# A change to a kernel

A Trainium2 kernel in raw Bass. Each change is traced through the code before it is run; then its result is given, and at the end why.

## The inputs

The reference program's inputs, by name, type and shape:

~~~text
r_dense_x: float32 [512, 128]
ids: int32 [512, 26]
tbl_0: float32 [1250, 128]
tbl_1: float32 [1000, 128]
tbl_2: float32 [1250, 128]
tbl_3: float32 [125000, 128]
tbl_4: float32 [12500, 128]
tbl_5: float32 [12500, 128]
tbl_6: float32 [12500, 128]
tbl_7: float32 [1250, 128]
tbl_8: float32 [1000, 128]
tbl_9: float32 [1000, 128]
tbl_10: float32 [1000, 128]
tbl_11: float32 [1250, 128]
tbl_12: float32 [12500, 128]
tbl_13: float32 [12500, 128]
tbl_14: float32 [12500, 128]
tbl_15: float32 [12500, 128]
tbl_16: float32 [1250, 128]
tbl_17: float32 [12500, 128]
tbl_18: float32 [1000, 128]
tbl_19: float32 [1000, 128]
tbl_20: float32 [1000, 128]
tbl_21: float32 [1250, 128]
tbl_22: float32 [1000, 128]
tbl_23: float32 [1250, 128]
tbl_24: float32 [1250, 128]
tbl_25: float32 [1000, 128]
W_top1: float32 [479, 512]
b_top1: float32 [512]
W_top2: float32 [512, 256]
b_top2: float32 [256]
W_top3: float32 [256, 1]
~~~

## The kernel

This version passes the check below.

~~~python
from contextlib import ExitStack
import concourse.bass as bass
from concourse import mybir
F32 = mybir.dt.float32
I32 = mybir.dt.int32
U32 = mybir.dt.uint32
F32R = mybir.dt.float32r
HIGH_BITS = 0xFFFFF000
ALU = mybir.AluOpType
ACT = mybir.ActivationFunctionType
P = 128
BATCH = 512
TILES = BATCH // P
FEATURES = 26
DIM = 128
SLOTS = FEATURES + 1
N1, N2 = 512, 256
C1, C2 = N1 // P, N2 // P
ONEHOT = [1, 8, 9, 10, 18, 19]
ROWS = 1000
RP = 125
RC = ROWS // RP
K = len(ONEHOT)
GATHERED = [f for f in range(FEATURES) if f not in ONEHOT]
SLOT_OF = ONEHOT + GATHERED + [FEATURES]
GROUP = 4
GROUPS = -(-(SLOTS - K) // GROUP)
PAIR = 2
BATCHES = -(-K // 2)
WHOLE = 3
SPLIT = [*range(WHOLE, K), *range(WHOLE)]
S = 4
R = P // S
FP = 32
QUADS = 4
RQ = R // QUADS
J = 4
NI = -(-SLOTS // J)
RECT = [2 * i * (i - 1) for i in range(NI + 1)]
PLACES = RECT[NI] + (J - 1) * NI
BANK = 512
def pair_places():
    for g in range(SLOTS):
        i, j = divmod(g, J)
        for f in range(g):
            place = RECT[i] + f if f < J * i else RECT[NI] + (J - 1) * i + f - J * i
            yield place, j, f, g
def dlrm_tower(nc, dense, ids, onehot_ids, tables, w1_pairs, w1_dense, b1, w2, b2, w3, out):
    with ExitStack() as ctx:
        def sb(name, shape, dt=F32):
            return ctx.enter_context(nc.sbuf_tensor(name, shape, dt))
        def sem(name):
            return ctx.enter_context(nc.semaphore(name))
        ones = sb("ones", [P, P])
        ident = sb("ident", [P, P])
        row_id = sb("row_id", [P, RC])
        raw = [sb(f"raw{i}", [RP, RC * DIM]) for i in range(WHOLE + 2)]
        raw = [raw[k if k < WHOLE else WHOLE + k % 2] for k in range(K)]
        upper = [sb(f"upper{i}", [RP, RC * DIM]) for i in range(2)]
        table_hi = [sb(f"table_hi{k}", [RP, RC * DIM], F32R) for k in range(K)]
        table_lo = [sb(f"table_lo{k}", [RP, RC * DIM], F32R) for k in range(K)]
        w1p_sb = sb("w1p_sb", [PLACES, J, N1])
        w1d_sb = sb("w1d_sb", [DIM, N1])
        w2_sb = sb("w2_sb", [P, C1, N2])
        w3_sb = sb("w3_sb", [P, C2])
        b1_sb = sb("b1_sb", [P, C1])
        b2_sb = sb("b2_sb", [P, C2])
        ids_sb = sb("ids_sb", [P, TILES, FEATURES], I32)
        id_rows = sb("id_rows", [RP, K, TILES * P], I32)
        onehot = [sb(f"onehot{b}", [RP, 2, RC, PAIR * P], F32R) for b in range(2)]
        dense_sb = sb("dense_sb", [P, TILES, DIM])
        x = [sb(f"x{b}", [P, FEATURES - K, DIM]) for b in range(2)]
        xt = [sb(f"xt{b}", [P, P, FP]) for b in range(2)]
        ahead = sb("ahead", [P, P, 2])
        dense_t = sb("dense_t", [P, S, R])
        gram = sb("gram", [P, SLOTS, R])
        pairs = sb("pairs", [P, S, PLACES])
        zt = sb("zt", [PLACES, S, J, R])
        h1 = sb("h1", [P, C1, P])
        h2 = sb("h2", [P, C2, P])
        y_row = sb("y_row", [1, BATCH])
        bank_t = [ctx.enter_context(nc.psum_tensor(f"bank_t{i}", [P, BANK], F32)) for i in range(2)]
        bank_g = [ctx.enter_context(nc.psum_tensor(f"bank_g{i}", [P, 2, BANK], F32)) for i in range(2)]
        bank_m = [ctx.enter_context(nc.psum_tensor(f"bank_m{i}", [P, BANK], F32)) for i in range(2)]
        dense_loaded = sem("dense_loaded")
        ids_loaded = sem("ids_loaded")
        table_loaded = [sem(f"table_loaded{k}") for k in range(K)]
        upper_ready = sem("upper_ready")
        hi_ready = sem("hi_ready")
        lo_ready = sem("lo_ready")
        weights_loaded = sem("weights_loaded")
        landed = [{s: sem(f"landed{b}_{s}") for s in range(K, FEATURES)} for b in range(2)]
        ones_ready = sem("ones_ready")
        const_ready = sem("const_ready")
        pads_ready = sem("pads_ready")
        id_rows_loaded = [sem(f"id_rows_loaded{i}") for i in range(3)]
        onehot_ready = sem("onehot_ready")
        looked_up = sem("looked_up")
        embedded = sem("embedded")
        ahead_moved = sem("ahead_moved")
        group_ready = sem("group_ready")
        dense_moved = sem("dense_moved")
        xt_dve, xt_act = sem("xt_dve"), sem("xt_act")
        gram_ready = sem("gram_ready")
        gram_half_ready = sem("gram_half_ready")
        gram_dve, gram_act = sem("gram_dve"), sem("gram_act")
        fold_ready = sem("fold_ready")
        pairs_dve, pairs_act = sem("pairs_dve"), sem("pairs_act")
        zt_ready = sem("zt_ready")
        zt_dve, zt_act = sem("zt_dve"), sem("zt_act")
        h1_ready = sem("h1_ready")
        h1_dve, h1_act = sem("h1_dve"), sem("h1_act")
        h2_ready = sem("h2_ready")
        h2_dve, h2_act = sem("h2_dve"), sem("h2_act")
        y_ready = sem("y_ready")
        y_done = sem("y_done")
        stored = sem("stored")
        ids_tiles = ids.rearrange("(p t) f -> p t f", t=TILES)
        dense_tiles = dense.rearrange("(p t) d -> p t d", t=TILES)
        def group_slots(g):
            return range(K + GROUP * g, min(K + GROUP * g + GROUP, SLOTS))
        def early_groups(t):
            return (0, 2, 2, GROUPS)[t]
        def group_bank(t, g):
            if g < early_groups(t):
                return (bank_t[g % 2] if g < 5 else bank_m[1])[:, :]
            return (bank_g[0][:, 0, :], bank_g[0][:, 1, :], bank_g[1][:, 0, :], bank_g[1][:, 1, :],
                    bank_m[1][:, :], bank_t[0][:, :])[g]
        def dve_groups(t):
            return range(4, 5) if t == 0 else range(0, GROUPS, 2)
        def groups_moved(t):
            by_dve = sum(len(dve_groups(i)) for i in range(t + 1))
            return by_dve, GROUPS * (t + 1) - by_dve
        def groups_after(k):
            first = 0 if k == 0 else groups_after(k - 1).stop
            return range(first, GROUPS if k == K - 1 else max(first, min(GROUPS, (0, 0, 1, 2, 3, 3, 5, 5)[k + 1])))
        def id_rows_part(u, k):
            return 2 if u else 0 if k < 2 else 1
        def batch_tables(b):
            return range(2 * b, min(2 * b + 2, K))
        split_place = {k: n for n, k in enumerate(SPLIT)}
        batches = [(u, b) for u in range(TILES // PAIR) for b in range(BATCHES)]
        batch_of = {ub: n for n, ub in enumerate(batches)}
        def load_id_rows(eng, u, ks):
            rows = onehot_ids[ks[0]:ks[-1] + 1, u * PAIR * P:(u + 1) * PAIR * P]
            eng.dma_start(id_rows[:, ks[0]:ks[-1] + 1, u * PAIR * P:(u + 1) * PAIR * P],
                          bass.AP(rows.tensor, rows.offset, [[0, RP], *[list(d) for d in rows.ap]])
                          ).then_inc(id_rows_loaded[id_rows_part(u, ks[0])], 16)
        block = ctx.enter_context(nc.Block())
        @block.sync
        def _(sp):
            sp.dma_start(ids_sb[:, :, :], ids_tiles).then_inc(ids_loaded, 16)
            for k, f in enumerate(ONEHOT):
                if k == 1:
                    load_id_rows(sp, 0, range(2, K))
                if k >= WHOLE + 2:
                    sp.wait_ge(lo_ready, split_place[k - 2] + 1)
                sp.dma_start(raw[k][:, :], tables[f].rearrange("(p c) d -> p (c d)", c=RC)).then_inc(table_loaded[k], 16)
            sp.dma_start(w1p_sb[:, :, :], w1_pairs).then_inc(weights_loaded, 16)
            sp.dma_start(w1d_sb[:, :], w1_dense).then_inc(weights_loaded, 16)
            sp.dma_start(w2_sb[:, :, :], w2.rearrange("(c p) n -> p c n", p=P)).then_inc(weights_loaded, 16)
            sp.dma_start(w3_sb[:, :], w3).then_inc(weights_loaded, 16)
            sp.dma_start(b1_sb[:, :], b1).then_inc(weights_loaded, 16)
            sp.dma_start(b2_sb[:, :], b2).then_inc(weights_loaded, 16)
            load_id_rows(sp, 1, range(K))
            sp.wait_ge(y_done, TILES)
            sp.dma_start(out.rearrange("b o -> o b"), y_row[:, :]).then_inc(stored, 16)
            sp.wait_ge(stored, 16)
        @block.gpsimd
        def _(pool):
            pool.iota(row_id[:, :], [[1, RC]], base=0, channel_multiplier=RC,
                      allow_small_or_imprecise_dtypes=True).then_inc(const_ready, 1)
            pool.wait_ge(ones_ready, 1)
            pool.affine_select(out=ident[:, :], in_=ones[:, :], compare_op=ALU.is_equal, fill=0.0, base=0,
                               pattern=[[-1, P]], channel_multiplier=1).then_inc(const_ready, 1)
            pool.wait_ge(ids_loaded, 16)
            for t in range(TILES):
                for g in range(GROUPS):
                    if t >= 2:
                        pool.wait_ge(group_ready, GROUPS * (t - 2) + g + 1)
                    for s in group_slots(g):
                        if s < FEATURES:
                            f = SLOT_OF[s]
                            pool.indirect_dma_start(
                                x[t % 2][:, s - K, :], None, tables[f][:, :],
                                bass.IndirectOffsetOnAxis(ap=ids_sb[:, t, f:f + 1], axis=0)).then_inc(landed[t % 2][s], 16)
        @block.tensor
        def _(pe):
            def look_up(u, k):
                b = k // 2
                n = batch_of[u, b]
                out = bank_t[n % 2][:, (k % 2) * PAIR * P:(k % 2 + 1) * PAIR * P]
                if (u, k) != (0, 0):
                    pe.wait_ge(onehot_ready, RC * (K * u + (k if (u, b) == (0, 0) else batch_tables(b)[-1]) + 1))
                if k == batch_tables(b)[0] and n >= 2:
                    pe.wait_ge(embedded, n - 1)
                if k == batch_tables(b)[0] and u == 1 and b > 0:
                    pe.wait_ge(xt_dve, groups_moved(1)[0])
                    pe.wait_ge(xt_act, groups_moved(1)[1])
                if u == 0 and k < WHOLE:
                    pe.wait_ge(table_loaded[k], 16)
                    for c in range(RC):
                        if k == 0:
                            pe.wait_ge(onehot_ready, c + 1)
                        mm = pe.matmul(out, raw[k][:, c * DIM:(c + 1) * DIM],
                                       onehot[n % 2].bitcast(F32)[:, k % 2, c, :], start=(c == 0), stop=(c == RC - 1))
                else:
                    if k >= WHOLE:
                        pe.wait_ge(hi_ready, split_place[k] + 1)
                    pe.wait_ge(lo_ready, split_place[k] + 1)
                    for c in range(RC):
                        for part, table in enumerate((table_hi, table_lo)):
                            mm = pe.matmul(out, table[k][:, c * DIM:(c + 1) * DIM], onehot[n % 2][:, k % 2, c, :],
                                           start=(c == 0 and part == 0), stop=(c == RC - 1 and part == 1))
                if k == batch_tables(b)[-1]:
                    mm.then_inc(looked_up, 1)
            def turn_group(t, g):
                if (t, g) == (1, 1):
                    pe.wait_ge(embedded, BATCHES + 1)
                if t == 2 and g < early_groups(t):
                    pe.wait_ge(embedded, 2 * BATCHES - 1 + g)
                if 2 <= g < min(5, early_groups(t)):
                    pe.wait_ge((xt_dve, xt_act)[g % 2], groups_moved(t - 1)[g % 2] + g // 2)
                if t in (1, 2) and g == 5:
                    pe.wait_ge(xt_dve, groups_moved(t - 1)[0] + 1)
                if t == 0 and g == 5:
                    pe.wait_ge(embedded, BATCHES)
                for n, s in enumerate(group_slots(g)):
                    if s < FEATURES:
                        pe.wait_ge(landed[t % 2][s], 16 * (t // 2) + 16)
                        rows = x[t % 2][:, s - K, :]
                    else:
                        pe.wait_ge(dense_loaded, 16)
                        rows = dense_sb[:, t, :]
                    mm = pe.transpose(group_bank(t, g)[:, n * P:(n + 1) * P], rows, ident[:, :])
                mm.then_inc(group_ready, 1)
            def grams(t):
                pe.wait_ge(xt_dve, groups_moved(t)[0])
                pe.wait_ge(xt_act, groups_moved(t)[1])
                pe.wait_ge(embedded, BATCHES * (t // PAIR + 1))
                if t == 3:
                    pe.wait_ge(ahead_moved, 1)
                for q in range(QUADS):
                    if q >= 2:
                        if t + 1 == TILES:
                            pe.wait_ge(gram_dve, t + q - 1)
                        pe.wait_ge(gram_act, QUADS * t + q - 1)
                    for n in range(RQ):
                        p0 = S * (q * RQ + n)
                        at = SLOTS * S * (n % GROUP)
                        mm = pe.matmul(bank_g[q % 2][0:FP * (S - 1) + SLOTS, n // GROUP, at:at + SLOTS * S],
                                       xt[t % 2].rearrange("d p f -> d (p f)")[:, FP * p0:FP * (p0 + S - 1) + SLOTS],
                                       xt[t % 2][:, p0:p0 + S, 0:SLOTS], start=True, stop=True)
                        if q == QUADS - 1 and n == GROUP - 1:
                            mm.then_inc(gram_half_ready, 1)
                    mm.then_inc(gram_ready, 1)
            def fold(t):
                pe.wait_ge(gram_dve, t + QUADS if t == TILES - 1 else t + 1)
                pe.wait_ge(gram_act, QUADS * t + QUADS)
                for i in range(NI):
                    g0, g1 = J * i, min(J * i + J, SLOTS)
                    mm = pe.transpose(bank_g[0][0:(g1 - g0) * R, i // GROUP, (i % GROUP) * P:(i % GROUP + 1) * P],
                                      gram[:, g0:g1, :], ident[:, :])
                    if i % GROUP == GROUP - 1 or i == NI - 1:
                        mm.then_inc(fold_ready, 1)
            def turn_pairs(t):
                pe.wait_ge(pairs_dve, t + 1)
                pe.wait_ge(pairs_act, t + 1)
                for s in range(S):
                    mm = pe.transpose(bank_g[1][0:PLACES, s // 2, (s % 2) * P:(s % 2 + 1) * P],
                                      pairs[:, s, :], ident[:, :])
                    if s % 2 == 1:
                        mm.then_inc(zt_ready, 1)
            def layer_1_dense(t, chunks):
                if t == 0:
                    pe.wait_ge(weights_loaded, 16 * 6)
                pe.wait_ge(dense_moved, t + 1)
                for n in chunks:
                    pe.matmul(bank_m[n // 2][:, (n % 2) * P:(n % 2 + 1) * P], w1d_sb[:, n * P:(n + 1) * P],
                              dense_t[:, :, :], start=(n % 2 == 0), stop=False, skip_group_check=True)
            def early_chunks(t):
                return (0, 0, 1, 2)[t]
            def layer_1_pairs(t):
                pe.wait_ge(zt_dve, t + 1)
                pe.wait_ge(zt_act, t + 1)
                for n in range(C1):
                    for j in range(J):
                        mm = pe.matmul(bank_m[n // 2][:, (n % 2) * P:(n % 2 + 1) * P], w1p_sb[:, j, n * P:(n + 1) * P],
                                       zt[:, :, j, :], start=False, stop=(j == J - 1), skip_group_check=True)
                    if n % 2 == 1:
                        mm.then_inc(h1_ready, 1)
            def layer_2(t):
                for n, m in ((0, 0), (0, 1), (1, 0), (1, 1), (2, 0), (3, 0), (2, 1), (3, 1)):
                    if (n, m) == (0, 0):
                        pe.wait_ge(h1_dve, t + 1)
                    if (n, m) == (2, 0):
                        pe.wait_ge(h1_act, t + 1)
                    mm = pe.matmul(bank_g[0][:, m, 0:P], w2_sb[:, n, m * P:(m + 1) * P], h1[:, n, :],
                                   start=(n == 0), stop=(n == C1 - 1))
                    if n == C1 - 1:
                        mm.then_inc(h2_ready, 1)
            def layer_3(t):
                for m in range(C2):
                    pe.wait_ge((h2_dve, h2_act)[m], t + 1)
                    mm = pe.matmul(bank_m[0][0:1, 0:P], w3_sb[:, m:m + 1], h2[:, m, :], start=(m == 0), stop=(m == C2 - 1))
                mm.then_inc(y_ready, 1)
            pe.wait_ge(const_ready, 2)
            pe.wait_ge(pads_ready, 4)
            for k in range(K):
                look_up(0, k)
                for g in groups_after(k):
                    turn_group(0, g)
            for t in range(TILES):
                grams(t)
                if t < 2:
                    look_up(1, 2 * t)
                if t == 2:
                    turn_group(3, 0)
                fold(t)
                if t < 2:
                    look_up(1, 2 * t + 1)
                if t == 2:
                    turn_group(3, 1)
                layer_1_dense(t, range(early_chunks(t)))
                turn_pairs(t)
                if t == 1:
                    look_up(1, 4)
                layer_1_dense(t, range(early_chunks(t), C1))
                layer_1_pairs(t)
                if t == 1:
                    for k in range(5, K):
                        look_up(1, k)
                if t < 2:
                    turn_group(t + 1, 0)
                if t == 2:
                    turn_group(3, 2)
                layer_2(t)
                if t < 2:
                    for g in range(1, GROUPS):
                        turn_group(t + 1, g)
                if t == 2:
                    for g in range(3, GROUPS):
                        turn_group(3, g)
                layer_3(t)
        def move_group(eng, eng_copy, done, t, g):
            slots = group_slots(g)
            n = len(slots)
            eng.wait_ge(group_ready, GROUPS * t + g + 1)
            move = eng_copy(xt[t % 2][:, :, slots[0]:slots[0] + n],
                            group_bank(t, g)[:, 0:n * P].rearrange("d (s p) -> d p s", p=P))
            move.then_inc(done, 1)
            if FEATURES in slots:
                eng_copy(dense_t[:, :, :],
                         group_bank(t, g)[:, (n - 1) * P:n * P].rearrange("d (r s) -> d s r", s=S)).then_inc(dense_moved, 1)
        def move_gram(eng_copy, q, s, banks=range(2)):
            rows = slice(FP * s, FP * s + SLOTS)
            src = bank_g[q % 2][rows, banks[0]:banks[-1] + 1, 0:GROUP * S * SLOTS].rearrange("f b (r s g) -> f b r s g", r=GROUP, s=S)
            r0 = q * RQ + GROUP * banks[0]
            dst = gram[rows, :, r0:r0 + GROUP * len(banks)].rearrange("f g (b r) -> f b r g", b=len(banks))
            return eng_copy(dst, src[:, :, :, s, :])
        def move_last_grams(eng, eng_copy, t, quadrants):
            for bank, ready, count in ((0, gram_half_ready, t + 1), (1, gram_ready, QUADS * t + QUADS)):
                eng.wait_ge(ready, count)
                for s in quadrants:
                    last = move_gram(eng_copy, QUADS - 1, s, range(bank, bank + 1))
            return last
        def dve_takes_part(t, q):
            return q == QUADS - 1 or t == TILES - 1
        def move_pairs(eng_copy, b):
            i0, i1 = GROUP * b, min(GROUP * b + GROUP, NI)
            for i in range(max(i0, 1), i1):
                np_ = (min(J * i + J, SLOTS) - J * i) * R
                src = bank_g[0][0:np_, b, (i - i0) * P:(i - i0 + 1) * P].rearrange("p (s f) -> p s f", s=S)
                eng_copy(pairs[0:np_, :, RECT[i]:RECT[i + 1]], src[:, :, 0:J * i])
            for j in range(1, J):
                n = (i1 if J * (i1 - 1) + j < SLOTS else i1 - 1) - i0
                rows = slice(R * j, R * j + R)
                src = bank_g[0][rows, b, 0:BANK].rearrange("p (i s f) -> p i s f", i=GROUP, s=S)
                dst = pairs[rows, :, RECT[NI]:].rearrange("p s (i f) -> p i s f", f=J - 1)
                last = eng_copy(dst[:, i0:i0 + n, :, 0:j], diagonal(bank_g[0], rows, b, J * i0, n, j))
            return last
        def diagonal(bank, rows, b, start, n, width):
            flat = bank[rows, b, :]
            ap = bass.AP(flat.tensor, flat.offset + start, [list(flat.ap[0]), [P + J, n], [FP, S], [1, width]])
            return ap
        @block.vector
        def _(dve):
            def copy(o, i):
                return dve.tensor_copy(o, i)
            def make_onehots(u, ks):
                n, i = batch_of[u, ks[0] // 2], ks[0] % 2
                dve.wait_ge(id_rows_loaded[id_rows_part(u, ks[0])], 16)
                if n >= 2:
                    dve.wait_ge(looked_up, n - 1)
                for c in range(RC):
                    dve.tensor_scalar(onehot[n % 2][:, i:i + len(ks), c, :],
                                      id_rows[:, ks[0]:ks[0] + len(ks), u * PAIR * P:(u + 1) * PAIR * P],
                                      row_id[0:RP, c:c + 1], None, ALU.is_equal).then_inc(onehot_ready, len(ks))
            def split_table(k):
                n = split_place[k]
                dve.wait_ge(table_loaded[k], 16)
                if 2 <= n < K - WHOLE + 2:
                    dve.wait_ge(hi_ready, n - 1)
                dve.tensor_scalar(upper[n % 2].bitcast(U32)[:, :], raw[k].bitcast(U32)[:, :], HIGH_BITS, None,
                                  ALU.bitwise_and).then_inc(upper_ready, 1)
                dve.wait_ge(upper_ready, n + 1)
                if k < WHOLE:
                    dve.tensor_copy(table_hi[k][:, :], upper[n % 2][:, :])
                dve.tensor_tensor(table_lo[k][:, :], raw[k][:, :], upper[n % 2][:, :], ALU.subtract).then_inc(lo_ready, 1)
            dve.memset(ones[:, :], 1.0).then_inc(ones_ready, 1)
            for b in range(2):
                dve.memset(xt[b][:, :, SLOTS:], 0.0).then_inc(pads_ready, 1)
            dve.memset(pairs[:, :, :], 0.0).then_inc(pads_ready, 1)
            dve.memset(gram[:, :, :], 0.0).then_inc(pads_ready, 1)
            dve.wait_ge(const_ready, 1)
            for k in batch_tables(0):
                make_onehots(0, [k])
            for b in range(1, BATCHES):
                for i, k in enumerate(batch_tables(b)):
                    if i == 1:
                        make_onehots(0, batch_tables(b))
                    if k >= WHOLE:
                        split_table(k)
            for t in range(TILES):
                if t == 0:
                    for k in range(WHOLE):
                        if k == WHOLE - 1:
                            for g in dve_groups(0):
                                move_group(dve, copy, xt_dve, 0, g)
                        split_table(k)
                    make_onehots(1, batch_tables(0))
                if t == 1:
                    for b in range(1, BATCHES):
                        make_onehots(1, batch_tables(b))
                for q in range(QUADS - 1):
                    if dve_takes_part(t, q):
                        dve.wait_ge(gram_ready, QUADS * t + q + 1)
                        move_gram(copy, q, 0)
                        move_gram(copy, q, 1).then_inc(gram_dve, 1)
                move_last_grams(dve, copy, t, range(2)).then_inc(gram_dve, 1)
                if t == 1:
                    dve.wait_ge(embedded, BATCHES + 1)
                    dve.tensor_copy(xt[1][:, :, 0:2], ahead[:, :, :]).then_inc(ahead_moved, 1)
                if t == 2:
                    move_group(dve, copy, xt_dve, t + 1, 0)
                dve.wait_ge(fold_ready, 2 * t + 1)
                move_pairs(copy, 0).then_inc(pairs_dve, 1)
                dve.wait_ge(zt_ready, 2 * t + 1)
                dve.tensor_copy(zt[:, 0:2, :, :], bank_g[1][0:PLACES, 0, 0:2 * P]).then_inc(zt_dve, 1)
                if t == 0:
                    dve.wait_ge(weights_loaded, 16 * 6)
                dve.wait_ge(h1_ready, 2 * t + 1)
                for n in range(2):
                    last = dve.tensor_scalar(h1[:, n, :], bank_m[0][:, n * P:(n + 1) * P], b1_sb[:, n:n + 1], 0.0,
                                             ALU.add, ALU.max)
                last.then_inc(h1_dve, 1)
                if t < 3:
                    move_group(dve, copy, xt_dve, t + 1, 2 if t == 2 else 0)
                dve.wait_ge(h2_ready, 2 * t + 1)
                dve.tensor_scalar(h2[:, 0, :], bank_g[0][:, 0, 0:P], b2_sb[:, 0:1], 0.0, ALU.add, ALU.max).then_inc(h2_dve, 1)
                for g in (range(2, GROUPS, 2) if t < 2 else range(4, GROUPS, 2) if t == 2 else ()):
                    move_group(dve, copy, xt_dve, t + 1, g)
                dve.wait_ge(y_ready, t + 1)
                dve.tensor_copy(y_row.rearrange("o (r s t) -> o t s r", s=S, t=TILES)[:, t, :, :],
                                bank_m[0][0:1, 0:P].rearrange("o (s r) -> o s r", s=S)).then_inc(y_done, 1)
        @block.scalar
        def _(act):
            def copy(o, i):
                return act.copy(o, i)
            def move_look_ups(u, b):
                n, ks = batch_of[u, b], batch_tables(b)
                act.wait_ge(looked_up, n + 1)
                for i in range(PAIR):
                    src = bank_t[n % 2][:, 0:len(ks) * PAIR * P].rearrange("d (k i p) -> d i p k", i=PAIR, p=P)
                    to = ahead if (u, b, i) == (1, 0, 1) else xt[i][:, :, ks[0]:ks[0] + len(ks)]
                    last = act.copy(to[:, :, :], src[:, i, :, :])
                last.then_inc(embedded, 1)
            def copy_upper(n):
                act.wait_ge(upper_ready, n + 1)
                act.copy(table_hi[SPLIT[n]][:, :], upper[n % 2][:, :]).then_inc(hi_ready, 1)
            load_id_rows(act, 0, batch_tables(0))
            act.dma_start(dense_sb[:, :, :], dense_tiles).then_inc(dense_loaded, 16)
            act.wait_ge(pads_ready, 4)
            copy_upper(0)
            for k in range(K):
                if 1 <= k < K - WHOLE:
                    copy_upper(k)
                if k == batch_tables(k // 2)[-1]:
                    move_look_ups(0, k // 2)
                for g in groups_after(k):
                    if g not in dve_groups(0):
                        move_group(act, copy, xt_act, 0, g)
            act.wait_ge(weights_loaded, 16 * 6)
            for t in range(TILES):
                for q in range(QUADS - 1):
                    act.wait_ge(gram_ready, QUADS * t + q + 1)
                    for s in (range(2, S) if dve_takes_part(t, q) else range(S)):
                        last = move_gram(copy, q, s)
                    last.then_inc(gram_act, 1)
                move_last_grams(act, copy, t, range(2, S)).then_inc(gram_act, 1)
                act.wait_ge(fold_ready, 2 * t + 2)
                move_pairs(copy, 1).then_inc(pairs_act, 1)
                act.wait_ge(zt_ready, 2 * t + 2)
                act.copy(zt[:, 2:4, :, :], bank_g[1][0:PLACES, 1, 0:2 * P]).then_inc(zt_act, 1)
                if t == 2:
                    move_group(act, copy, xt_act, t + 1, 1)
                if t < 2:
                    move_look_ups(1, t)
                act.wait_ge(h1_ready, 2 * t + 2)
                for n in range(2, 4):
                    last = act.activation(h1[:, n, :], bank_m[1][:, (n - 2) * P:(n - 1) * P], ACT.Relu, bias=b1_sb[:, n:n + 1])
                last.then_inc(h1_act, 1)
                if t == 1:
                    move_look_ups(1, 2)
                act.wait_ge(h2_ready, 2 * t + 2)
                act.activation(h2[:, 1, :], bank_g[0][:, 1, 0:P], ACT.Relu, bias=b2_sb[:, 1:2]).then_inc(h2_act, 1)
                for g in (range(1, GROUPS, 2) if t < 2 else range(3, GROUPS, 2) if t == 2 else ()):
                    move_group(act, copy, xt_act, t + 1, g)
def kernel(**inputs):
    import numpy as np
    import concourse.bacc as bacc
    from concourse.bass_utils import run_bass_kernel_spmd
    w1 = np.asarray(inputs["W_top1"])
    n_pairs = SLOTS * (SLOTS - 1) // 2
    w1_pairs = np.zeros((PLACES, J, N1), w1.dtype)
    for place, j, f, g in pair_places():
        a, b = sorted((SLOT_OF[f], SLOT_OF[g]))
        w1_pairs[place, j] = w1[a * SLOTS - a * (a + 1) // 2 + b - a - 1]
    data = {
        "dense": np.asarray(inputs["r_dense_x"]),
        "ids": np.asarray(inputs["ids"]),
        "onehot_ids": np.asarray(inputs["ids"])[:, ONEHOT].T.reshape(K, P, TILES).transpose(0, 2, 1).reshape(K, TILES * P),
        "w1_pairs": w1_pairs,
        "w1_dense": w1[n_pairs:],
        "b1": np.asarray(inputs["b_top1"]).reshape(C1, P).T,
        "w2": np.asarray(inputs["W_top2"]),
        "b2": np.asarray(inputs["b_top2"]).reshape(C2, P).T,
        "w3": np.asarray(inputs["W_top3"]).reshape(C2, P).T,
    }
    for f in range(FEATURES):
        data[f"table_{f}"] = np.asarray(inputs[f"tbl_{f}"])
    nc = bacc.Bacc("TRN2", target_bir_lowering=False, num_devices=1)
    arrays, aps = {}, {}
    for name, a in data.items():
        arrays[f"in_{name}"] = np.ascontiguousarray(a)
        aps[name] = nc.dram_tensor(f"in_{name}", a.shape, mybir.dt.from_np(a.dtype), kind="ExternalInput").ap()
    out = nc.dram_tensor("out_y", (BATCH, 1), F32, kind="ExternalOutput").ap()
    dlrm_tower(nc, aps["dense"], aps["ids"], aps["onehot_ids"], [aps[f"table_{f}"] for f in range(FEATURES)], aps["w1_pairs"],
               aps["w1_dense"], aps["b1"], aps["w2"], aps["b2"], aps["w3"], out)
    r = run_bass_kernel_spmd(nc, [arrays], core_ids=[0])
    return r.results[0]["out_y"]
~~~

## The check

Each version is built for the chip and then run in the instruction-level simulator with its race detector on. The run must end, and the outputs must be finite and agree with the reference within bounds. A version can fail by a data race, a semaphore race, a deadlock, NaN or inf, wrong values, a read of memory that it has not written, or a refusal by the build. The simulator fills memory that was never written with NaN and refuses most reads of bytes that still belong to an earlier tile.

## Change 1, to the kernel above

~~~diff
--- before.py
+++ after.py
@@ -102,7 +102,6 @@
         dense_moved = sem("dense_moved")
         xt_dve, xt_act = sem("xt_dve"), sem("xt_act")
         gram_ready = sem("gram_ready")
-        gram_half_ready = sem("gram_half_ready")
         gram_dve, gram_act = sem("gram_dve"), sem("gram_act")
         fold_ready = sem("fold_ready")
         pairs_dve, pairs_act = sem("pairs_dve"), sem("pairs_act")
@@ -197,6 +196,7 @@
                 if k == batch_tables(b)[0] and u == 1 and b > 0:
                     pe.wait_ge(xt_dve, groups_moved(1)[0])
                     pe.wait_ge(xt_act, groups_moved(1)[1])
+                    pe.wait_ge(dense_moved, 2)
                 if u == 0 and k < WHOLE:
                     pe.wait_ge(table_loaded[k], 16)
                     for c in range(RC):
@@ -225,6 +225,8 @@
                     pe.wait_ge(xt_dve, groups_moved(t - 1)[0] + 1)
                 if t == 0 and g == 5:
                     pe.wait_ge(embedded, BATCHES)
+                if (t, g) == (3, 0):
+                    pe.wait_ge(dense_moved, 3)
                 for n, s in enumerate(group_slots(g)):
                     if s < FEATURES:
                         pe.wait_ge(landed[t % 2][s], 16 * (t // 2) + 16)
@@ -241,22 +243,15 @@
                 if t == 3:
                     pe.wait_ge(ahead_moved, 1)
                 for q in range(QUADS):
-                    if q >= 2:
-                        if t + 1 == TILES:
-                            pe.wait_ge(gram_dve, t + q - 1)
-                        pe.wait_ge(gram_act, QUADS * t + q - 1)
-                    for n in range(RQ):
-                        p0 = S * (q * RQ + n)
-                        at = SLOTS * S * (n % GROUP)
-                        mm = pe.matmul(bank_g[q % 2][0:FP * (S - 1) + SLOTS, n // GROUP, at:at + SLOTS * S],
-                                       xt[t % 2].rearrange("d p f -> d (p f)")[:, FP * p0:FP * (p0 + S - 1) + SLOTS],
-                                       xt[t % 2][:, p0:p0 + S, 0:SLOTS], start=True, stop=True)
-                        if q == QUADS - 1 and n == GROUP - 1:
-                            mm.then_inc(gram_half_ready, 1)
+                    for r in range(RQ):
+                        for a in range(S):
+                            p = S * (q * RQ + r) + a
+                            mm = pe.matmul(bank_g[q // 2][FP * a:FP * a + FP, q % 2, SLOTS * r:SLOTS * (r + 1)],
+                                           xt[t % 2][:, p, :], xt[t % 2][:, p, 0:SLOTS], start=True, stop=True)
                     mm.then_inc(gram_ready, 1)
             def fold(t):
-                pe.wait_ge(gram_dve, t + QUADS if t == TILES - 1 else t + 1)
-                pe.wait_ge(gram_act, QUADS * t + QUADS)
+                pe.wait_ge(gram_dve, QUADS // 2 * (t + 1))
+                pe.wait_ge(gram_act, QUADS // 2 * (t + 1))
                 for i in range(NI):
                     g0, g1 = J * i, min(J * i + J, SLOTS)
                     mm = pe.transpose(bank_g[0][0:(g1 - g0) * R, i // GROUP, (i % GROUP) * P:(i % GROUP + 1) * P],
@@ -305,7 +300,7 @@
                     mm = pe.matmul(bank_m[0][0:1, 0:P], w3_sb[:, m:m + 1], h2[:, m, :], start=(m == 0), stop=(m == C2 - 1))
                 mm.then_inc(y_ready, 1)
             pe.wait_ge(const_ready, 2)
-            pe.wait_ge(pads_ready, 4)
+            pe.wait_ge(pads_ready, 3)
             for k in range(K):
                 look_up(0, k)
                 for g in groups_after(k):
@@ -352,20 +347,10 @@
             if FEATURES in slots:
                 eng_copy(dense_t[:, :, :],
                          group_bank(t, g)[:, (n - 1) * P:n * P].rearrange("d (r s) -> d s r", s=S)).then_inc(dense_moved, 1)
-        def move_gram(eng_copy, q, s, banks=range(2)):
-            rows = slice(FP * s, FP * s + SLOTS)
-            src = bank_g[q % 2][rows, banks[0]:banks[-1] + 1, 0:GROUP * S * SLOTS].rearrange("f b (r s g) -> f b r s g", r=GROUP, s=S)
-            r0 = q * RQ + GROUP * banks[0]
-            dst = gram[rows, :, r0:r0 + GROUP * len(banks)].rearrange("f g (b r) -> f b r g", b=len(banks))
-            return eng_copy(dst, src[:, :, :, s, :])
-        def move_last_grams(eng, eng_copy, t, quadrants):
-            for bank, ready, count in ((0, gram_half_ready, t + 1), (1, gram_ready, QUADS * t + QUADS)):
-                eng.wait_ge(ready, count)
-                for s in quadrants:
-                    last = move_gram(eng_copy, QUADS - 1, s, range(bank, bank + 1))
-            return last
-        def dve_takes_part(t, q):
-            return q == QUADS - 1 or t == TILES - 1
+        def move_gram(eng, eng_copy, done, t, q):
+            eng.wait_ge(gram_ready, QUADS * t + q + 1)
+            src = bank_g[q // 2][:, q % 2, 0:SLOTS * RQ].rearrange("p (r g) -> p g r", g=SLOTS)
+            eng_copy(gram[:, :, RQ * q:RQ * (q + 1)], src).then_inc(done, 1)
         def move_pairs(eng_copy, b):
             i0, i1 = GROUP * b, min(GROUP * b + GROUP, NI)
             for i in range(max(i0, 1), i1):
@@ -411,7 +396,6 @@
             for b in range(2):
                 dve.memset(xt[b][:, :, SLOTS:], 0.0).then_inc(pads_ready, 1)
             dve.memset(pairs[:, :, :], 0.0).then_inc(pads_ready, 1)
-            dve.memset(gram[:, :, :], 0.0).then_inc(pads_ready, 1)
             dve.wait_ge(const_ready, 1)
             for k in batch_tables(0):
                 make_onehots(0, [k])
@@ -432,12 +416,8 @@
                 if t == 1:
                     for b in range(1, BATCHES):
                         make_onehots(1, batch_tables(b))
-                for q in range(QUADS - 1):
-                    if dve_takes_part(t, q):
-                        dve.wait_ge(gram_ready, QUADS * t + q + 1)
-                        move_gram(copy, q, 0)
-                        move_gram(copy, q, 1).then_inc(gram_dve, 1)
-                move_last_grams(dve, copy, t, range(2)).then_inc(gram_dve, 1)
+                for q in range(1, QUADS, 2):
+                    move_gram(dve, copy, gram_dve, t, q)
                 if t == 1:
                     dve.wait_ge(embedded, BATCHES + 1)
                     dve.tensor_copy(xt[1][:, :, 0:2], ahead[:, :, :]).then_inc(ahead_moved, 1)
@@ -480,7 +460,7 @@
                 act.copy(table_hi[SPLIT[n]][:, :], upper[n % 2][:, :]).then_inc(hi_ready, 1)
             load_id_rows(act, 0, batch_tables(0))
             act.dma_start(dense_sb[:, :, :], dense_tiles).then_inc(dense_loaded, 16)
-            act.wait_ge(pads_ready, 4)
+            act.wait_ge(pads_ready, 3)
             copy_upper(0)
             for k in range(K):
                 if 1 <= k < K - WHOLE:
@@ -492,12 +472,8 @@
                         move_group(act, copy, xt_act, 0, g)
             act.wait_ge(weights_loaded, 16 * 6)
             for t in range(TILES):
-                for q in range(QUADS - 1):
-                    act.wait_ge(gram_ready, QUADS * t + q + 1)
-                    for s in (range(2, S) if dve_takes_part(t, q) else range(S)):
-                        last = move_gram(copy, q, s)
-                    last.then_inc(gram_act, 1)
-                move_last_grams(act, copy, t, range(2, S)).then_inc(gram_act, 1)
+                for q in range(0, QUADS, 2):
+                    move_gram(act, copy, gram_act, t, q)
                 act.wait_ge(fold_ready, 2 * t + 2)
                 move_pairs(copy, 1).then_inc(pairs_act, 1)
                 act.wait_ge(zt_ready, 2 * t + 2)
~~~

### Trace

1. The diff in order:
- `gram_half_ready` disappears.
- `look_up` gains `pe.wait_ge(dense_moved, 2)` for u=1, b>0.
- `turn_group` gains `dense_moved` 3 at (3, 0).
- `grams` issues one matmul per sample into `bank_g[q // 2]`, bank `q % 2`, and drops the mid-loop waits.
- `fold` waits for both gram semaphores at 2(t+1).
- PE's `pads_ready` wait goes from 4 to 3.
- `move_gram` becomes one copy per q; `move_last_grams` and `dve_takes_part` go.
- The gram memset goes.
- DVE takes q=1,3.
- ACT's pads wait becomes 3.
- ACT takes q=0,2.

2. Constants: SLOTS=27, K=6, GROUPS=ceil(21/4)=6, BATCHES=3, R=32, RQ=8, S=4. Group 5 covers slot 26 only, the dense one.

3. Does every reference to `gram_half_ready` go? Its increment was in the replaced `grams` loop and its wait in the deleted `move_last_grams`. No use remains.

4. Are the matmul operands legal? The output is 32 partitions at 0, 32, 64 or 96. Its columns are 27r to 27r+26, ending at 8*27=216 of 512, so it stays in one bank. The stationary operand is `xt[:, p, :]`, 128 by 32, and the moving one is 128 by 27. M=32 matches the output rows. The Trainium skill's TensorE page allows column tiles at those four starts. These tiles all use the full row range, so the row-tile collision in one bank does not arise.

5. Do the indices match the old layout? Formerly row FP*s+f, column (g, r) held sample S*(q*RQ+r)+s. Now q=0, r=0, a=0 gives p=0 at partitions 0..31. q=2, r=3, a=1 gives p=4*19+1=77 at partitions 32..63, gram r=19. The last, q=3, r=7, a=3, gives p=127, r=31. The copy reads `(r g) -> p g r`, shape [128,27,8], into `gram[:, :, 8q:8q+8]`. The mapping is unchanged.

6. Can a start flag spoil a neighbour? `start=True` clears bits over the bank and quadrant without clearing data, as the Trainium skill's PSUM page says. Every matmul is a complete group, so nothing accumulates afterwards.

7. Is `gram` fully written without its memset? Each bank receives all 128 partitions by 216 columns. Four copies cover r 0..31 for all 27 g. Rows 32a+27 to 32a+31 come from the `xt` pad columns 27..31, set to 0.0 on DVE and never written by slot moves. Those gram rows are finite zeros. The fold transpose therefore sees no unwritten byte.

8. Pads: two `xt` memsets and one `pairs` memset give 3 increments. Both waits ask for 3, so neither hangs and neither passes before all three finish.

9. Do the four quadrants need the removed waits? q=0..3 use bank_g[0]/0, bank_g[0]/1, bank_g[1]/0, bank_g[1]/1, each once per tile. While ACT reads q=0, PE writes another bank; DVE's q=1 is again another. There is no same-bank overlap. The waits guarded two-way bank reuse that no longer exists.

10. Who used these banks before `grams(t)`? Before t=0, groups 0..3 sit there, and the `xt_dve`/`xt_act` waits at the top cover their moves. Later, `layer_2` output in bank_g[0] is read by the h2 operations, and `layer_3` waits for both. `zt` reads of bank_g[1] are waited for by `layer_1_pairs`. Groups 2 and 3 at t=1,2 lie in bank_g[1] and are covered by the xt waits. Group (3, g) uses bank_t or bank_m[1].

11. Counts: PE posts `gram_ready` 4 per tile. ACT waits 4t+1 and 4t+3, DVE 4t+2 and 4t+4. Each posts 2 per tile, so `fold` at 2, 4, 6, 8 is exact, from one producer per semaphore. `fold` then overwrites bank_g[0] only after all four moves. ACT and DVE write disjoint r slices of `gram`, and those writes follow the previous fold because PE posted `gram_ready` later in its order.

12. Removed waits may have ordered other reads. ACT moves group 5 with two copies: `xt_act` rises after the first, `dense_moved` after the second. Can PE overwrite the bank during the second?
- t=0: group 5 is in bank_t[0]. `look_up(1, 0)` and (1, 1) are n=3, bank_t[1]. The next bank_t[0] writer is `turn_group(1, 0)`, after `layer_1_dense(0)` waited for `dense_moved` 1.
- t=1: the next writer is `look_up(1, 2)`, n=4, bank_t[0], straight after `grams(1)`. Here the second copy would be exposed, but `pe.wait_ge(dense_moved, 2)` covers it.
- t=2: `turn_group(3, 0)` writes bank_t[0] before `fold(2)`; the new wait for 3 covers it.
- t=3: group 5 is in bank_m[1]; `layer_1_dense(3)` waits for 4 first.

13. Can the new waits hang? The second `dense_moved` increment comes at the end of ACT's t=0 body, from group (1, 5), which PE issues before `grams(1)`. The third is at the end of ACT's t=1 body, from PE's (2, 5). Neither needs the waiting PE instruction. Group 5 always goes to ACT, so the semaphore has one source.

14. Does the y copy lose its guard? DVE reads bank_m[0] for tile t-1. PE's next write there is `layer_1_dense(t)` or, at t=0,1, its later chunks, always after `fold(t)`, whose `gram_dve` wait is for DVE moves placed after that copy. Between `grams` and `fold` PE writes only bank_t.

15. Is `xt` overwritten too early? DVE's `ahead` copy into `xt[1][:, :, 0:2]` at t=1 follows its q=3 move, which waited for `gram_ready` 8, so all matmuls of `grams(1)` are complete. It also still waits for `embedded` 4. ACT's look-up moves wait for `looked_up` increments issued after the relevant `grams`. Tile t+2's group moves wait for later transposes.

16. Does DVE reach its moves? At t=1 it first builds onehots for n=4 and 5, needing `looked_up` 3 and 4. The fourth comes from `look_up(1, 1)` before `fold(0)` finishes its successors, so no cycle forms. `grams` now asks less of DVE than before.

17. Weighing: no fault has been found. The riskiest new access is `look_up(1, 2)` writing bank_t[0] beside ACT's dense copy, closed by `pe.wait_ge(dense_moved, 2)`. The other exposure, a NaN from gram pad rows, is closed by the 32-wide stationary operand with zeroed pads. The forecast is a pass, with slight doubt left for a builder rule on 32-column tiles.

Verdict before the run: it passes the check (chance of passing: 91 in 100).

### Result

The version passed the check. It also gave the right result on a Trainium2 chip.

## Why change 1 passed

A near version failed with a data race:

~~~text
PsumBankConflict: PSUM bank conflict (core 0): PE WRITE(bank_t0) and the earlier Activation READ(bank_t0) both use PSUM bank 0, partitions 0-31, and nothing orders them: the earlier instruction is Activation instruction #35 and engine PE is only synchronized with Activation instructions through #34.
Prior Instruction I-1728 : ACT TensorCopy out=[dt.float32@dense_t_set:[[128, 128], [1, 128]]] in=[dt.float32@bank_t0_set:[[512, 128], [1, 4], [4, 32]]]  update:S[dense_moved]++1
[cut]
~~~

From that version to this one:

~~~diff
--- before.py
+++ after.py
@@ -197,4 +197,5 @@
                     pe.wait_ge(xt_dve, groups_moved(1)[0])
                     pe.wait_ge(xt_act, groups_moved(1)[1])
+                    pe.wait_ge(dense_moved, 2)
                 if u == 0 and k < WHOLE:
                     pe.wait_ge(table_loaded[k], 16)
@@ -225,4 +226,6 @@
                 if t == 0 and g == 5:
                     pe.wait_ge(embedded, BATCHES)
+                if (t, g) == (3, 0):
+                    pe.wait_ge(dense_moved, 3)
                 for n, s in enumerate(group_slots(g)):
                     if s < FEATURES:
~~~

The weakest place is `bank_t[0]` under ACT's second copy of group 5. `move_group` raises `xt_act` after the first copy and `dense_moved` only after the copy into `dense_t`, so the `xt_act` wait at the top of `grams` does not cover that read. The old loop did: at q=2, `pe.wait_ge(gram_act, QUADS * t + q - 1)` waited for an ACT gram move placed after the dense copy. The new loop has no such wait before `fold`.

For tile 1, `look_up(1, 2)` (batch 4, `bank_t[4 % 2]`) runs between `grams(1)` and `fold(1)`. Without `pe.wait_ge(dense_moved, 2)` nothing orders its write after the copy. The near version's message fits this pair: the prior instruction is ACT #35, which writes `dense_t` and updates `dense_moved`, and PE is synchronized only through #34. Counting ACT's instructions with its two `dma_start` calls makes #35 the tile 1 dense copy; that the writer is `look_up(1, 2)` is likely, since the message gives only PE and `bank_t0`.

For tile 2, `turn_group(3, 0)` writes `bank_t[0]` before `fold(2)`, and the wait for 3 covers it; that wait's removal alone is not run. The rule comes from the message and agrees with the Trainium skill's PSUM page: two engines on one bank and quadrant must be ordered. The version also passed on the chip.

The trace in hindsight. The forecast was right. Step 12 decided it: it separated the `xt_act` increment from the `dense_moved` increment and followed `bank_t[0]` to its next writer for each tile, finding `look_up(1, 2)` at n=4 and `turn_group(3, 0)`. Step 13 showed that the added waits cannot hang, with group 5 always on ACT. The result settles step 17's doubt about 32-column tiles: the build, the simulator and the chip all accepted them. It also bears out steps 5 and 7 on the sample layout and on `gram` without its memset.

To carry over. When waits inside a PE loop are removed because their own banks are no longer reused, check which other reads on the waited engine they ordered. Where one group is moved by two copies with separate semaphores, follow the second copy to the next write of its bank.
